# A change to a kernel

A Trainium2 kernel in raw Bass. Each change is traced through the code before it is run; then its result is given, and at the end why.

## The inputs

From the reference program:

~~~python
kernel_name = 'mk_gps_d1_gnn_r8_3eda02'
~~~

The reference program's inputs, by name, type and shape:

~~~text
x: float32 [6250, 256]
src: int32 [200000]
dst: int32 [200000]
L0_gnn_W: float32 [256, 256]
L0_gnn_att_src: float32 [8, 32]
L0_gnn_att_dst: float32 [8, 32]
L0_gnn_bias: float32 [256]
L0_mix_Wqkv: float32 [768, 256]
L0_mix_bqkv: float32 [768]
L0_mix_Wproj: float32 [256, 256]
L0_mix_bproj: float32 [256]
L0_mix_temperature: float32 [1, 8, 1, 1]
L0_ffn_gate_w: float32 [256, 16]
L0_ffn_gate_b: float32 [16]
L0_ffn_w1: float32 [16, 256, 512]
L0_ffn_b1: float32 [16, 512]
L0_ffn_w2: float32 [16, 512, 256]
L0_ffn_b2: float32 [16, 256]
L0_ffn_gamma: float32 [256]
L0_ffn_beta: float32 [256]
~~~

## The kernel

This version passes the check below. Parts that the changes do not touch are left out, as marked.

~~~python
from contextlib import ExitStack
import concourse.bass as bass
from concourse import mybir
F32 = mybir.dt.float32
BF16 = mybir.dt.bfloat16
I32 = mybir.dt.int32
U32 = mybir.dt.uint32
ALU = mybir.AluOpType
ACT = mybir.ActivationFunctionType
AXX = mybir.AxisListType.X
RMAX = bass.bass_isa.ReduceOp.max
P = 128
N = 6250
E = 200000
D = 256
H = 8
C = D // H
T = 50
NFULL = N // P
NREST = N - NFULL * P
# ... lines 21 to 28 stand in the diff
FEAT = (DIAGS - 1) * C
FCH = FEAT // P
UNITS = H + 1
WRAP = C + DIAGS - 1
NEXP, FF = 16, 512
SLOT_ROWS = 2 * P
# ... lines 35 to 40 left out
LN_EPS = 1e-5
# ... lines 42 to 44 left out
SCALE = float(C) ** 0.25
SLOPE = 0.2
PAD_DST = 1 << 20
# ... lines 48 to 53 stand in the diff
    eng.wait_ge(sem, value)
# ... lines 55 to 60 left out
def ring(eng, count, slots, body):
    for j in range(slots):
        body(j, j)
    with eng.Fori(1, count // slots) as i:
        for j in range(slots):
            body(i * slots + j, j)
# ... lines 67 to 70 left out
def moments(dve, mv, st):
    m, v = mv[:, :, 0], mv[:, :, 1]
    dve.tensor_tensor(m, st[:, :, 1], st[:, :, 4], ALU.subtract)
    dve.tensor_tensor(st[:, :, 0], st[:, :, 2], st[:, :, 5], ALU.add)
    dve.drain()
    dve.tensor_tensor(v, m, m, ALU.mult)
    dve.drain()
    dve.tensor_scalar(v, v, 0.25, None, ALU.mult)
    dve.tensor_tensor(m, st[:, :, 1], st[:, :, 4], ALU.add)
    dve.drain()
    dve.scalar_tensor_tensor(out=v, in0=st[:, :, 0], scalar=1.0 / D, in1=v, op0=ALU.mult, op1=ALU.add)
    dve.tensor_scalar(m, m, 0.5, None, ALU.mult)
    dve.drain()
def bcast_rows(ap, n):
    return ap.unsqueeze(0).broadcast_to([P, n])
def gps_layer(nc, x, src, dst, gnn_W, att_src, att_dst, gnn_bias, Wqkv, bqkv, Wproj, bproj, temperature,
              gate_w, gate_b, w1, b1, w2, b2, gamma, beta, out):
    top = ExitStack()
    def sb(name, shape, dt=F32, ctx=None):
        return (ctx or top).enter_context(nc.sbuf_tensor(name, shape, dt))
    def ps(name, shape, ctx):
        return ctx.enter_context(nc.psum_tensor(name, shape, F32))
    def sem(name, ctx=None):
        return (ctx or top).enter_context(nc.semaphore(name))
    with top:
        node_rows = nc.dram_tensor("node_rows", (T * P, ROW), F32).ap()
        qn_dram = nc.dram_tensor("qn_dram", (T * P, D), F32).ap()
        src_pad = nc.dram_tensor("src_pad", (CHUNKS, CHUNK), I32).ap()
        dst_pad = nc.dram_tensor("dst_pad", (CHUNKS, CHUNK), I32).ap()
        slot_x = nc.dram_tensor("slot_x", ((SPARE + 1) * SLOT_ROWS, D), F32).ap()
        slot_y = nc.dram_tensor("slot_y", (SLOT_TILES * SLOT_ROWS, D), F32).ap()
        gram_dram = nc.dram_tensor("gram_dram", (H, C, 2 * C), F32).ap()
        sums_dram = nc.dram_tensor("sums_dram", (2, D), F32).ap()
        b1_cols = nc.dram_tensor("b1_cols", (NEXP, P, FF // P), F32).ap()
        resid = sb("resid", [P, T, D])
        ident = sb("ident", [P, P])
# ... lines 107 to 114 left out
        b_gnn = sb("b_gnn", [P, D])
        acc = sb("acc", [P, T, ROW])
        early = ExitStack()
# ... lines 118 to 140 left out
        with ExitStack() as c:
# ... lines 142 to 144 left out
            gw_t = sb("gw_t", [P, 2, D], ctx=c)
# ... lines 146 to 153 stand in the diff
            b1_t = sb("b1_t", [P, NEXP * FF // P], ctx=c)
            st6 = sb("st6", [P, T, 6], ctx=c)
            pt = [ps(f"s1_pt{i}", [P, 512], c) for i in range(2)]
            pw = ps("s1_pw", [P, 512], c)
# ... lines 158 to 165 left out
            scratch_out = sem("scratch_out", c)
# ... lines 167 to 172 left out
            var_ready = sem("var_ready", c)
            std_ready = sem("std_ready", c)
# ... lines 175 to 184 left out
            def _(sp):
# ... lines 186 to 190 left out
                sp.dma_start(resid[0:NREST, NFULL, :], x[NFULL * P:N, :]).then_inc(x_rest_in, 16)
# ... lines 192 to 203 left out
                full = E // CHUNK
                rest = E - full * CHUNK
# ... lines 206 to 215 stand in the diff
            @block.gpsimd
            def _(pool):
                pool.memset(ident[:], 0.0)
# ... lines 219 to 231 left out
            def _(dve):
                dve.memset(resid[:, NFULL:T, :], 0.0).then_inc(x_zeroed, 1)
                dve.memset(att_bd[:], 0.0).then_inc(att_zeroed, 1)
                dve.memset(pad_s[:], 0).then_inc(pads_set, 1)
                dve.memset(pad_i[:], PAD_DST).then_inc(pads_set, 1)
                dve.memset(zrow[:], 0.0).then_inc(pads_set, 1)
# ... lines 238 to 246 left out
                for t in range(T):
                    if t % (NFULL // 4) == 0 and t < NFULL:
                        dve.wait_ge(x_in[t // (NFULL // 4)], 16)
# ... lines 250 to 254 left out
                dve.tensor_scalar(rstd[:], mv[:, :, 1], LN_EPS, None, ALU.add).then_inc(var_ready, 1)
# ... lines 256 to 301 left out
        with ExitStack() as c:
# ... lines 303 to 410 left out
                def body(t, s):
                    pe.wait_ge(xt_ready, t + 1)
                    wait(pe, row_ready, t)
                    wait(pe, qkv_taken, t)
                    for o, lo, hi in ((p_row[:, 0:W_Q], 0, W_Q), (p_qk[:], W_Q, W_Q + 2 * D), (p_v[:, 0:D], W_Q + 2 * D, W_Q + 3 * D)):
                        for kc in range(2):
                            mm = pe.matmul(o, xt[s][:, kc, :], w_cat[:, kc, lo:hi], start=(kc == 0), stop=(kc == 1))
                    mm.then_inc(projected, 1)
                    if not (isinstance(t, int) and t == T - 1):
                        turn(t + 1, 1 - s)
                    if not (isinstance(t, int) and t < 2):
                        sums(t - 2, s)
# ... lines 423 to 496 left out
            def _(pool):
                def body(t, s):
                    pool.wait_ge(k_ready, t + 1)
                    wait(pool, q_out[s], (t - s) * 8)
                    pool.tensor_tensor(qst[s][:].rearrange("p (h e) -> p h e", h=H), qk[s][:, 0:D].rearrange("p (h e) -> p h e", h=H),
                                       inv[s][:, 0:H].unsqueeze(2).broadcast_to([P, H, C]), ALU.mult).then_inc(q_ready, 1)
                    wait(pool, summed, t - 1)
                    for u in range(KV_UNITS, H):
                        products(pool, feat[s][:, u, :], kk[s], u)
                    tail = tail1[s][:, :, 0:HT].rearrange("p g (j a i) -> p g j a i", j=4, a=2)
                    k4 = kk[s][:].rearrange("p (g j) e -> p g j e", g=2)
                    pool.tensor_tensor(tail[:, :, :, 0, :], k4[:, :, :, 0:C], k4[:, :, :, DIAGS - 1:WRAP], ALU.mult)
                    pool.tensor_copy(tail[:, :, :, 1, :], k4[:, :, :, 0:C]).then_inc(pool_feats, 1)
                pairs(pool, T, body)
            @block.sync
            def _(sp):
                def body(t, s):
                    sp.wait_ge(row_ready, t + 1)
                    sp.dma_start(node_rows[bass.ts(t, P), :], row[s][:]).then_inc(row_out[s], 16)
                    sp.wait_ge(q_ready, t + 1)
                    sp.dma_start(qn_dram[bass.ts(t, P), :], qst[s][:]).then_inc(q_out[s], 16)
                pairs(sp, T, body)
                for s in range(2):
                    sp.wait_ge(row_out[s], T // 2 * 16)
# ... lines 521 to 529 stand in the diff
            ci = sb("ci", [1, CHUNKS], I32, ctx=c)
            cf = sb("cf", [1, CHUNKS], ctx=c)
            scol = sb("scol", [P, G4], ctx=c)
            cmp = sb("cmp", [P, G4, CHUNKS], ctx=c)
            ccol = sb("ccol", [P, G4], ctx=c)
# ... lines 535 to 550 stand in the diff
            gcol_in = sem("gcol_in", c)
# ... lines 552 to 554 left out
            b_ready = sem("b_ready", c)
            b_turned = sem("b_turned", c)
            rows_in = [sem(f"rows_in{i}", c) for i in range(G4)]
# ... lines 558 to 564 left out
            def _(sp):
# ... lines 566 to 576 left out
                gt, st = gram_dram.tensor, sums_dram.tensor
# ... lines 578 to 589 left out
            def _(pool):
                pool.iota(ci[:], [[1, CHUNKS]], base=0, channel_multiplier=0).then_inc(chunk_nr, 1)
                pool.wait_ge(gmax_part, 1)
# ... lines 593 to 599 stand in the diff
                dve.tensor_reduce(gmax[:], a_s[:].rearrange("p t h -> p h t"), AXX, ALU.max).then_inc(gmax_part, 1)
                dve.wait_ge(first_in, 16)
                dve.wait_ge(chunk_nr, 1)
                dve.tensor_scalar(fd[:], fd[:], P.bit_length() - 1, None, ALU.arith_shift_right)
# ... lines 604 to 609 left out
                dve.tensor_tensor(fdf[:], fdf[:], cf[:], ALU.add).then_inc(g_ready, 1)
                dve.wait_ge(g_spread, 1)
                for g in range(G4):
                    dve.tensor_scalar(cmp[:, g, 1:CHUNKS], p_g[:, 1:CHUNKS], scol[:, g:g + 1], None, ALU.is_le)
                dve.drain()
                dve.tensor_reduce(ccol[:], cmp[:, :, 1:CHUNKS], AXX, ALU.add)
# ... lines 616 to 623 stand in the diff
                dve.drain()
                dve.scalar_tensor_tensor(out=adm[:, :, H:2 * H], in0=shift[:], scalar=SLOPE, in1=shift[:], op0=ALU.mult, op1=ALU.max)
                dve.drain()
                for part in range(3):
                    dve.tensor_copy(adm_parts[:, :, part, :], adm[:])
                    dve.drain()
                    if part < 2:
                        dve.tensor_tensor(adm[:], adm[:], adm_parts[:, :, part, :], ALU.subtract)
# ... lines 632 to 646 stand in the diff
                                  sum_sb[:].rearrange("p (h e) -> p h e", h=H), SCALE ** 4 * C_COEF, None, ALU.mult)
                dve.tensor_tensor(mix_w[:, :, :, 0], gcol[:], coef[:].unsqueeze(1).broadcast_to([P, H, FCH]), ALU.mult)
# ... lines 649 to 653 left out
            def _(pe):
                pe.wait_ge(g_ready, 1)
# ... lines 656 to 676 stand in the diff
            qq = sb("qq", [P, H, WRAP], ctx=c)
# ... lines 678 to 683 left out
            p_m = [ps(f"p_m{i}", [P, 512], c) for i in range(2)]
# ... lines 685 to 688 left out
            q_in = sem("q_in", c)
            q_doubled = sem("q_doubled", c)
# ... lines 691 to 695 left out
            yt_in_psum = sem("yt_in_psum", c)
# ... lines 697 to 703 stand in the diff
            sel_wide = sem("sel_wide", c)
# ... lines 705 to 708 left out
            weight_ready = sem("weight_ready", c)
            msg_ready = sem("msg_ready", c)
# ... lines 711 to 717 stand in the diff
                with eng.Fori(1, T) as i:
                    for k in range(OCT):
                        body(i * OCT + k, k, i, i - 1)
                for k in range(OCT):
                    body(T * OCT + k, k, None, T - 1)
                with eng.Fori(T + 1, STEPS // OCT) as i:
                    for k in range(OCT):
                        body(i * OCT + k, k, None, None)
            def units(k):
                return (H - 1, H) if k == OCT - 1 else (k,)
            def pe_st(j):
# ... lines 729 to 760 stand in the diff
                def take(n, u):
                    act.wait_ge(feat_turned, n + 1)
                    wait(act, feat_t_used, n - 2)
# ... lines 764 to 781 stand in the diff
            def _(dve):
                def select(s, j):
                    wait(dve, sel_wide, s - 1)
                    wait(dve, sel_turned, s - 1)
                    for u in range(TC):
# ... lines 787 to 791 left out
                def accumulate(s, j, b):
                    a = acc[:, bass.ds(b, 1), :].rearrange("p a f -> p (a f)")
                    dve.wait_ge(msg_summed, s + 1)
                    dve.tensor_tensor(a, a, p_m[j % 2][:, 0:ROW], ALU.add).then_inc(acc_added, 1)
                def query(k, tile, last):
                    if last is not None and k == 1:
# ... lines 798 to 801 left out
                        dve.tensor_tensor(yn[:].rearrange("p (h e) -> p h e", h=H), y3[:, :, 1:V1],
                                          ry[:].unsqueeze(2).broadcast_to([P, H, C]), ALU.mult).then_inc(y_taken, 1)
# ... lines 804 to 809 left out
                    if tile is not None:
                        if k == 0:
                            dve.wait_ge(q_in, tile * 16 + 16)
                            dve.tensor_copy(qq[:, :, 0:C], qs[:].rearrange("p (h e) -> p h e", h=H))
                            dve.tensor_copy(qq[:, :, C:WRAP], qs[:].rearrange("p (h e) -> p h e", h=H)[:, :, 0:WRAP - C]).then_inc(q_doubled, 1)
# ... lines 815 to 818 left out
                def body(s, k, tile, last):
# ... lines 820 to 831 stand in the diff
                    dve.tensor_tensor(l[:], l[:], pe3[:, :, H:2 * H], ALU.subtract).then_inc(logit_ready, 1)
                    if not (isinstance(s, int) and s < 2):
# ... lines 834 to 841 stand in the diff
                    dve.drain()
                    accumulate(s, s % R, block_of(s))
                dve.drain()
            @block.tensor
            def _(pe):
                def turn(s, j):
                    pe.wait_ge(sel_ready, s + 1)
                    wait(pe, sel_t_ready, s)
                    for u in range(TC):
                        mm = pe.transpose(pe_st(j)[:, u * P:(u + 1) * P], sel_bf[j % 2][:, u, :], ident_bf[:])
                    mm.then_inc(sel_turned, 1)
                def block_of(s):
                    return pe.value_load(blk_row[0:1, bass.ds(s, 1)], min_val=0, max_val=T - 1)
                def spread(s, j, b):
                    wait(pe, logit_ready, s)
                    pe.wait_ge(sel_t_ready, s + 1)
                    for u in range(TC):
                        for part in range(3):
                            mm = pe.matmul(p_e(j)[:, u * 2 * H:(u + 1) * 2 * H], sel_t[j % 2][:, u * P:(u + 1) * P],
                                           adm_parts[:, bass.ds(b, 1), part, :].rearrange("p a f -> p (a f)"), start=(part == 0), stop=(part == 2))
                    mm.then_inc(dst_spread, 1)
                def aggregate(s, j):
                    wait(pe, acc_added, s - 1)
# ... lines 865 to 871 stand in the diff
                    wait(pe, feat_t_ready, n if u == 0 else n - 1)
                    for m in range(FCH):
                        mm = pe.transpose(p_ft[u % 2][:, m * P:(m + 1) * P], feat[u % 3][:, m * P:(m + 1) * P], ident[:])
                    mm.then_inc(feat_turned, 1)
                def sum_features(tile, u):
# ... lines 877 to 880 left out
                    for m in range(FCH):
# ... lines 882 to 885 left out
                        mm = pe.matmul(o, feat_t[u % 3][:, m * P:(m + 1) * P], w, start=False, stop=(u == H and m == FCH - 1),
                                       skip_group_check=True)
                    mm.then_inc(feat_t_used, 1)
                def body(s, k, tile, last):
# ... lines 890 to 894 left out
                    if last is not None:
                        if k == 0:
                            sum_features(last, H)
                        if k == 2:
                            pe.wait_ge(y_taken, last + 1)
                            wait(pe, mix_added, last)
                            for m in range(2):
                                mm = pe.transpose(p_o[:, m * P:(m + 1) * P], yn[:, m * P:(m + 1) * P], ident[:])
                            mm.then_inc(yt_in_psum, 1)
                        if k == 4:
                            pe.wait_ge(yt_ready, last + 1)
                            for m in range(2):
                                mm = pe.matmul(p_o[:, 0:D], yt[:, m * P:(m + 1) * P], wp_t[:, m, :], start=(m == 0), stop=(m == 1))
                            mm.then_inc(mix_ready, 1)
# ... lines 909 to 923 left out
        PHASES, TP = 5, T // 5
        xl = acc[:, :, 0:D]
        top_w = sb("top_w", [P, T, 2], ctx=late)
        places = sb("places", [P, 2, T], I32, ctx=late)
# ... lines 928 to 932 left out
        with ExitStack() as c:
# ... lines 934 to 939 left out
            std_ready = sem("m_std_ready", c)
# ... lines 941 to 973 left out
            scaled = sem("scaled", c)
            biased = sem("biased", c)
            xl_ready = sem("xl_ready", c)
# ... lines 977 to 985 left out
            places_ready = sem("places_ready", c)
            ends_ready = sem("ends_ready", c)
            padded = sem("padded", c)
            sent = sem("sent", c)
            ecol_ready = sem("ecol_ready", c)
            erow_in_psum = sem("erow_in_psum", c)
# ... lines 992 to 997 stand in the diff
                sp.dma_start(gb[:], bcast_rows(gate_b, NEXP)).then_inc(w_in, 16)
# ... lines 999 to 1001 left out
                for e in range(NEXP):
                    n = sp.value_load(offs_i[0:1, e:e + 1], min_val=e * EXP_TILES * SLOT_ROWS, max_val=e * EXP_TILES * SLOT_ROWS + N)
                    sp.dma_start(slot_x[bass.ds(n, SLOT_ROWS), :].rearrange("(p a) f -> p a f", p=P), zpad[:]).then_inc(padded, 16)
# ... lines 1005 to 1040 stand in the diff
                dve.tensor_scalar(offs[:], iota_row[:, 0:NEXP], float(EXP_TILES * SLOT_ROWS), None, ALU.mult)
# ... lines 1042 to 1048 stand in the diff
                    dve.tensor_tensor(lgt[:, span, :], p_l[ph % 2][:, 0:PC].rearrange("p (t e) -> p t e", e=NEXP),
                                      gb[:].unsqueeze(1).broadcast_to([P, TP, NEXP]), ALU.add).then_inc(logits_taken, 1)
# ... lines 1051 to 1059 left out
                    for k in range(2):
                        dve.tensor_tensor(oh[k][:, span, :], idf[:, span, k:k + 1].broadcast_to([P, TP, NEXP]),
                                          iota_row[:, 0:NEXP].unsqueeze(1).broadcast_to([P, TP, NEXP]), ALU.is_equal)
                    dve.drain()
# ... lines 1064 to 1069 stand in the diff
                    dve.tensor_tensor_scan(run[:].rearrange("p e t -> p (e t)"), keep[:].rearrange("p e t -> p (e t)"),
                                           toe[:].rearrange("p e t -> p (e t)"), 0.0, ALU.mult, ALU.add)
# ... lines 1072 to 1079 left out
                    for k in range(2):
                        dve.tensor_tensor(oh_pos[k][:], oh[k][:, span, :], pos[:], ALU.mult)
                    dve.drain()
                    for k in range(2):
# ... lines 1084 to 1089 stand in the diff
                dve.drain()
# ... lines 1091 to 1123 left out
                dve.tensor_scalar(ecol[:, 1:2], begin[:], float(SPARE), None, ALU.add).then_inc(ecol_ready, 1)
# ... lines 1125 to 1146 left out
            def _(act):
                def body(u, s):
# ... lines 1149 to 1157 stand in the diff
            @block.tensor
            def _(pe):
                def turn(u, s):
                    pe.wait_ge(xl_ready, 2 * u + 2)
                    wait(pe, xt_ready, u - 1)
                    for a in range(2):
                        for k in range(2):
                            mm = pe.transpose(p_x[s][:, (2 * a + k) * P:(2 * a + k + 1) * P], xl[:, 2 * u + a, k * P:(k + 1) * P], ident[:])
                    mm.then_inc(x_turned, 1)
                def gate(u, s):
                    pe.wait_ge(xt_ready, u + 1)
                    if u % (TP // 2) == 0:
                        wait(pe, logits_taken, u // (TP // 2) - 1)
                    for a in range(2):
                        t = 2 * u + a
                        col = t % TP * NEXP
                        for k in range(2):
                            mm = pe.matmul(p_l[t // TP % 2][:, col:col + NEXP], xt[s][:, (2 * a + k) * P:(2 * a + k + 1) * P], gw[:, k, :],
                                           start=(k == 0), stop=(k == 1))
                    mm.then_inc(logits, 1)
                def rank(ph):
                    pe.wait_ge(tri_ready, 1)
                    pe.wait_ge(cnt_ready, ph + 1)
                    wait(pe, places_ready, ph - 1)
                    c2 = cnt[:].rearrange("p t e -> p (t e)")
                    pe.matmul(p_r[ph % 2][:, 0:PC], tri[:], c2, start=True, stop=True)
# ... lines 1184 to 1194 stand in the diff
                for k in range(2):
                    mm = pe.matmul(p_e[0:1, k * P:(k + 1) * P], ecol[:, k:k + 1], ident[:], start=True, stop=True)
                mm.then_inc(erow_in_psum, 1)
            @block.gpsimd
# ... lines 1199 to 1215 stand in the diff
            HALVES = SLOT_ROWS // P
# ... lines 1217 to 1240 left out
            def _(sp):
                def body(t, s):
                    e = sp.value_load(exp_row[0:1, bass.ds(t, 1)], min_val=0, max_val=NEXP - 1)
                    q = sp.value_load(tile_row[0:1, bass.ds(t, 1)], min_val=0, max_val=SPARE)
                    wait(sp, x_turned, t - WR + 1)
                    sp.dma_start(xs[s][:], slot_x[bass.ts(q, SLOT_ROWS), :].rearrange("(p a) f -> p a f", a=HALVES)).then_inc(x_in[s], 16)
                    wait(sp, y_ready, t - WR + 1)
                    sp.dma_start(wa[s][:], w1v[:, bass.ds(e, 1), :, :].rearrange("k a c f -> k (a c) f")).then_inc(w_in[s], 16)
                    sp.dma_start(ba[s][:], b1_cols[bass.ds(e, 1), :, :].rearrange("a p c -> p (a c)")).then_inc(w_in[s], 16)
                    sp.dma_start(wb[s][:], w2v[:, bass.ds(e, 1), :, :].rearrange("k a c f -> k (a c) f")).then_inc(w_in[s], 16)
                    sp.dma_start(bb[s][:], b2[bass.ds(e, 1), :].broadcast_to([P, D])).then_inc(w_in[s], 16)
# ... lines 1252 to 1255 left out
            def _(pe):
                def turn(t, s):
                    pe.wait_ge(x_in[s], (t - s) * (16 // WR) + 16)
                    wait(pe, xt_ready, t)
                    for k in range(2):
                        for a in range(HALVES):
                            mm = pe.transpose(p_x[:, k * SLOT_ROWS + a * P:k * SLOT_ROWS + (a + 1) * P],
# ... lines 1263 to 1281 left out
                def body(t, s):
                    first(t, s)
                    if not (isinstance(t, int) and t == SLOT_TILES - 1):
                        turn(t + 1, (s + 1) % WR)
                    if not (isinstance(t, int) and t == 0):
                        second(t - 1, (s - 1) % WR)
# ... lines 1288 to 1292 left out
                def body(t, s):
                    act.wait_ge(hidden, t + 1)
                    act.wait_ge(w_in[s], w_loaded(t, s))
                    wait(act, y_in_psum, t - 1)
                    for m in range(KF):
                        a = act.activation(ht[s % 2][:, m, :], p_h[s % 2][:, m * SLOT_ROWS:(m + 1) * SLOT_ROWS], ACT.Relu, bias=ba[s][:, m:m + 1])
                    a.then_inc(ht_ready, 1)
# ... lines 1300 to 1306 left out
                def body(t, s):
                    if not (isinstance(t, int) and t >= SLOT_TILES - 2):
                        turned(t + 2, (s + 2) % WR)
                    dve.wait_ge(y_in_psum, t + 1)
                    dve.wait_ge(w_in[s], w_loaded(t, s))
                    wait(dve, y_out[s % 2], (t - s % 2) * 8)
                    dve.tensor_tensor(ysb[s % 2][:], p_y[s % 2][:].rearrange("p (a f) -> p a f", a=HALVES),
                                      bb[s][:].unsqueeze(1).broadcast_to([P, HALVES, D]), ALU.add).then_inc(y_ready, 1)
# ... lines 1315 to 1319 left out
                def body(t, s):
                    pool.wait_ge(y_ready, t + 1)
                    pool.dma_start(slot_y[bass.ts(t, SLOT_ROWS), :].rearrange("(p a) f -> p a f", a=HALVES), ysb[s][:]).then_inc(y_out[s], 16)
# ... lines 1323 to 1419 left out
~~~

## The check

Each version is built for the chip and then run in the instruction-level simulator with its race detector on. The run must end, and the outputs must be finite and agree with the reference within bounds. A version can fail by a data race, a semaphore race, a deadlock, NaN or inf, wrong values, a read of memory that it has not written, or a refusal by the build. The simulator fills memory that was never written with NaN and refuses most reads of bytes that still belong to an earlier tile.

## Change 1, to the kernel above

~~~diff
--- before.py
+++ after.py
@@ -21,8 +21,8 @@
 BLOCKS = -(-N // P)
 TILES_PER_CHUNK = 4
 CHUNK = TILES_PER_CHUNK * P
-CHUNKS = -(-E // CHUNK)
-STEPS = CHUNKS + BLOCKS
+CHUNKS = 392
+STEPS = CHUNKS + BLOCKS - 1
 ROW = D + H
 V1 = C + 1
 DIAGS = C // 2 + 1
@@ -48,6 +48,7 @@
 R = 4
 OCT = 8
 assert STEPS % OCT == 0 and STEPS // OCT > T + 1 and OCT % R == 0
+assert CHUNKS * CHUNK >= E and CHUNKS == OCT * (T - 1)
 def wait(eng, sem, value):
     if isinstance(value, int) and value <= 0:
         return
@@ -146,8 +147,8 @@
             att_bd = sb("att_bd", [P, 2, 2 * H], ctx=c)
             zrow = sb("zrow", [P, D], ctx=c)
             temp_b = sb("temp_b", [P, H], ctx=c)
-            pad_i = sb("pad_i", [P, CHUNKS * CHUNK - E], I32, ctx=c)
-            pad_s = sb("pad_s", [P, CHUNKS * CHUNK - E], I32, ctx=c)
+            pad_i = sb("pad_i", [P, CHUNK], I32, ctx=c)
+            pad_s = sb("pad_s", [P, CHUNK], I32, ctx=c)
             iota_i = sb("iota_i", [P, P], I32, ctx=c)
             iota_ci = sb("iota_ci", [P, 1], I32, ctx=c)
             b1_raw = sb("b1_raw", [NEXP * FF // P, P], ctx=c)
@@ -206,10 +207,11 @@
                 for lst, pad, pads in ((src, src_pad, pad_s), (dst, dst_pad, pad_i)):
                     sp.dma_start(pad[0:full, :], lst[0:full * CHUNK].rearrange("(a b) -> a b", b=CHUNK)).then_inc(scratch_out, 16)
                     sp.dma_start(pad[full:full + 1, 0:rest], lst[full * CHUNK:E].unsqueeze(0)).then_inc(scratch_out, 16)
-                    sp.dma_start(pad[full:full + 1, rest:CHUNK], pads[0:1, :]).then_inc(scratch_out, 16)
+                    sp.dma_start(pad[full:full + 1, rest:CHUNK], pads[0:1, 0:CHUNK - rest]).then_inc(scratch_out, 16)
+                    sp.dma_start(pad[full + 1:CHUNKS, :], pads[0:CHUNKS - full - 1, :]).then_inc(scratch_out, 16)
                 sp.dma_start(slot_x[SPARE * SLOT_ROWS:(SPARE + 1) * SLOT_ROWS, :].rearrange("(t p) f -> p t f", p=P),
                              zrow[:].unsqueeze(1).broadcast_to([P, SLOT_ROWS // P, D])).then_inc(scratch_out, 16)
-                sp.wait_ge(scratch_out, 7 * 16)
+                sp.wait_ge(scratch_out, 9 * 16)
                 sp.wait_ge(copied, len(turns) + 1)
                 sp.dma_start(b1_cols.rearrange("e p c -> p e c"), b1_t[:].rearrange("p (e c) -> p e c", e=NEXP)).then_inc(b1_out, 16)
                 sp.wait_ge(b1_out, 16)
@@ -521,9 +523,11 @@
                     sp.wait_ge(q_out[s], T // 2 * 16)
         G4 = 4
         SP_ = G4 * P
-        src_t = sb("src_t", [P, SP_, TILES_PER_CHUNK], I32, ctx=early)
         dst_t = sb("dst_t", [P, SP_, TILES_PER_CHUNK], ctx=early)
         blk_row = sb("blk_row", [1, SP_], I32, ctx=early)
+        slot_row = sb("slot_row", [1, SP_], I32, ctx=early)
+        need_row = sb("need_row", [1, SP_], I32, ctx=early)
+        first_row = sb("first_row", [1, CHUNKS], I32, ctx=early)
         with ExitStack() as c:
             fd = sb("fd", [1, CHUNKS], I32, ctx=c)
             fdf = sb("fdf", [1, CHUNKS], ctx=c)
@@ -535,16 +539,18 @@
             bcol = sb("bcol", [P, G4], ctx=c)
             b128 = sb("b128", [P, G4], ctx=c)
             cidx = sb("cidx", [P, G4], I32, ctx=c)
-            s_rows = [sb(f"s_rows{i}", [P, CHUNK], I32, ctx=c) for i in range(G4)]
+            quad = sb("quad", [P, G4], I32, ctx=c)
+            slotcol = sb("slotcol", [P, G4], ctx=c)
+            needcol = sb("needcol", [P, G4], ctx=c)
             d_rows = [sb(f"d_rows{i}", [P, CHUNK], I32, ctx=c) for i in range(G4)]
-            s_f = sb("s_f", [P, CHUNK], ctx=c)
             d_f = sb("d_f", [P, CHUNK], ctx=c)
             gmax = sb("gmax", [P, H], ctx=c)
             gmax_all = sb("gmax_all", [P, H], ctx=c)
             shift = sb("shift", [P, T, H], ctx=c)
             p_g = ps("p_g", [P, 512], c)
             p_b = ps("p_b", [P, 512], c)
-            p_s = ps("p_s", [P, 512], c)
+            p_slot = ps("p_slot", [P, 512], c)
+            p_need = ps("p_need", [P, 512], c)
             p_d = ps("p_d", [P, 512], c)
             first_in = sem("first_in", c)
             sums_out = sem("sums_out", c)
@@ -593,7 +599,6 @@
                 pool.partition_all_reduce(gmax_all[:], gmax[:], P, RMAX).then_inc(gmax_ready, 1)
                 pool.wait_ge(b_ready, 1)
                 for g in range(G4):
-                    pool.indirect_dma_start(s_rows[g][:], None, src_pad, bass.IndirectOffsetOnAxis(ap=cidx[:, g:g + 1], axis=0)).then_inc(rows_in[g], 16)
                     pool.indirect_dma_start(d_rows[g][:], None, dst_pad, bass.IndirectOffsetOnAxis(ap=cidx[:, g:g + 1], axis=0)).then_inc(rows_in[g], 16)
             @block.vector
             def _(dve):
@@ -616,8 +621,15 @@
                 dve.drain()
                 dve.tensor_copy(cidx[:], ccol[:])
                 dve.tensor_tensor(bcol[:], scol[:], ccol[:], ALU.subtract)
-                dve.drain()
-                dve.tensor_scalar(b128[:], bcol[:], float(P), None, ALU.mult).then_inc(b_ready, 1)
+                dve.tensor_scalar(needcol[:], ccol[:], 1.0, None, ALU.add)
+                dve.tensor_copy(first_row[:], fdf[:])
+                dve.drain()
+                dve.tensor_scalar(quad[:], cidx[:], R.bit_length() - 1, None, ALU.arith_shift_right)
+                dve.tensor_scalar(b128[:], bcol[:], float(P), None, ALU.mult)
+                dve.drain()
+                dve.tensor_copy(slotcol[:], quad[:])
+                dve.drain()
+                dve.scalar_tensor_tensor(out=slotcol[:], in0=slotcol[:], scalar=-float(R), in1=ccol[:], op0=ALU.mult, op1=ALU.add).then_inc(b_ready, 1)
                 dve.wait_ge(gmax_ready, 1)
                 dve.tensor_tensor(shift[:], adm[:, :, 0:H], gmax_all[:].unsqueeze(1).broadcast_to([P, T, H]), ALU.add)
                 dve.memset(acc[:], 0.0)
@@ -632,15 +644,15 @@
                         dve.drain()
                 dve.wait_ge(b_turned, 1)
                 dve.tensor_scalar(blk_row[:], p_b[0:1, :], float(T - 1), None, ALU.min)
+                dve.tensor_copy(slot_row[:], p_slot[0:1, :])
+                dve.tensor_copy(need_row[:], p_need[0:1, :])
                 for g in range(G4):
-                    dve.wait_ge(rows_in[g], 32)
+                    dve.wait_ge(rows_in[g], 16)
                     wait(dve, rows_turned, g)
-                    dve.tensor_copy(s_f[:], s_rows[g][:])
                     dve.tensor_copy(d_f[:], d_rows[g][:])
                     dve.drain()
                     dve.tensor_scalar(d_f[:], d_f[:], b128[:, g:g + 1], None, ALU.subtract).then_inc(rows_ready, 1)
                     dve.wait_ge(rows_turned, g + 1)
-                    dve.tensor_copy(src_t[:, g * P:(g + 1) * P, :].rearrange("p s u -> p u s"), p_s[:].rearrange("p (u s) -> p u s", u=4))
                     dve.tensor_copy(dst_t[:, g * P:(g + 1) * P, :].rearrange("p s u -> p u s"), p_d[:].rearrange("p (u s) -> p u s", u=4)).then_inc(lists_ready, 1)
                 dve.wait_ge(gcol_in, (4 * FCH + 5) * 16)
                 dve.tensor_scalar(vsum_w[:].rearrange("p (h e) -> p h e", h=H)[:, :, 1:V1],
@@ -656,21 +668,23 @@
                 pe.matmul(p_g[:, 0:CHUNKS], ones[0:1, :], fdf[:], start=True, stop=True).then_inc(g_spread, 1)
                 pe.wait_ge(b_ready, 1)
                 for g in range(G4):
-                    mm = pe.matmul(p_b[0:1, g * P:(g + 1) * P], bcol[:, g:g + 1], ident[:], start=True, stop=True)
+                    for bank, col in ((p_b, bcol), (p_slot, slotcol), (p_need, needcol)):
+                        mm = pe.matmul(bank[0:1, g * P:(g + 1) * P], col[:, g:g + 1], ident[:], start=True, stop=True)
                 mm.then_inc(b_turned, 1)
                 for g in range(G4):
                     pe.wait_ge(rows_ready, g + 1)
                     wait(pe, lists_ready, g)
-                    for bank, f in ((p_s, s_f), (p_d, d_f)):
-                        for u in range(TILES_PER_CHUNK):
-                            mm = pe.transpose(bank[:, u * P:(u + 1) * P], f[:, u * P:(u + 1) * P], ident[:])
+                    d3 = d_f[:].rearrange("c (p u) -> c u p", u=TILES_PER_CHUNK)
+                    for u in range(TILES_PER_CHUNK):
+                        mm = pe.transpose(p_d[:, u * P:(u + 1) * P], d3[:, u, :], ident[:])
                     mm.then_inc(rows_turned, 1)
         TC = TILES_PER_CHUNK
         with ExitStack() as c:
             idx = [sb(f"idx{i}", [P, TC], I32, ctx=c) for i in range(R)]
-            msg = [sb(f"msg{i}", [P, TC, ROW], ctx=c) for i in range(R)]
+            rows_g = sb("rows_g", [P, R, TC, ROW], ctx=c)
+            msg = [sb(f"msg{i}", [P, TC, ROW], ctx=c) for i in range(2)]
             sel_bf = [sb(f"sel_bf{i}", [P, TC, P], BF16, ctx=c) for i in range(2)]
-            sel = [sb(f"sel{i}", [P, TC * P], ctx=c) for i in range(R)]
+            sel = [sb(f"sel{i}", [P, TC * P], ctx=c) for i in range(2)]
             sel_t = [sb(f"sel_t{i}", [P, TC * P], BF16, ctx=c) for i in range(2)]
             lg = [sb(f"lg{i}", [P, TC, H], ctx=c) for i in range(2)]
             qs = sb("qs", [P, D], ctx=c)
@@ -697,7 +711,8 @@
             yt_ready = sem("yt_ready", c)
             mix_ready = sem("mix_ready", c)
             mix_added = sem("mix_added", c)
-            idx_ready = sem("idx_ready", c)
+            idx_in = [sem(f"idx_in{i}", c) for i in range(R)]
+            chunks_in = sem("chunks_in", c)
             gather_opened = sem("gather_opened", c)
             gathered = [sem(f"gathered{i}", c) for i in range(R)]
             sel_ready = sem("sel_ready", c)
@@ -711,7 +726,6 @@
             msg_summed = sem("msg_summed", c)
             acc_added = sem("acc_added", c)
             block = c.enter_context(nc.Block())
-            AHEAD = R - 1
             def rounds(eng, body):
                 for k in range(OCT):
                     body(k, k, 0, None)
@@ -729,32 +743,55 @@
                 return p_st[:, (j % 2) * TC * P:(j % 2 + 1) * TC * P]
             def p_e(j):
                 return p_eb[:, (j % 2) * TC * 2 * H:(j % 2 + 1) * TC * 2 * H]
+            def chunk_in(ch, j):
+                return (ch - j) * (16 * TC // R) + 16 * TC
             @block.gpsimd
             def _(pool):
-                def body(s, j):
-                    wait(pool, msg_summed, s - (R - 1))
-                    pool.wait_ge(idx_ready, s + 1)
+                def last_use(ch):
+                    return pool.value_load(first_row[0:1, bass.ds(ch - (R - 1), 1)], min_val=1, max_val=STEPS)
+                def body(ch, j, done):
+                    if done is not None:
+                        pool.wait_ge(msg_ready, done)
+                    pool.wait_ge(idx_in[j], (ch - j) * (16 // R) + 16)
                     pool.sem_inc(gather_opened, 1)
                     for u in range(TC):
-                        pool.indirect_dma_start(msg[j][:, u, :], None, node_rows,
+                        pool.indirect_dma_start(rows_g[:, j, u, :], None, node_rows,
                                                 bass.IndirectOffsetOnAxis(ap=idx[j][:, u:u + 1], axis=0)).then_inc(gathered[j], 16)
-                ring(pool, STEPS, R, body)
+                    if not (isinstance(ch, int) and ch == 0):
+                        k = (j - 1) % R
+                        pool.wait_ge(gathered[k], chunk_in(ch - 1, k))
+                        pool.sem_inc(chunks_in, 1)
+                for j in range(R):
+                    body(j, j, None)
+                with pool.Fori(1, CHUNKS // R) as i:
+                    done = [last_use(i * R + j) for j in range(R)]
+                    for j in range(R):
+                        body(i * R + j, j, done[j])
+                pool.wait_ge(gathered[R - 1], chunk_in(CHUNKS - 1, R - 1))
+                pool.sem_inc(chunks_in, 1)
             @block.sync
             def _(sp):
-                sp.dma_start(qs[:], qn_dram[0:P, :]).then_inc(q_in, 16)
-                with sp.Fori(1, T) as t:
-                    sp.wait_ge(q_doubled, t)
+                def body(ch, j):
+                    if not (isinstance(ch, int) and ch < R):
+                        sp.wait_ge(gathered[j], chunk_in(ch - R, j))
+                    sp.dma_start(idx[j][:], src_pad[bass.ds(ch, 1), :].rearrange("a (p u) -> (a p) u", u=TC)).then_inc(idx_in[j], 16)
+                def query(t):
+                    wait(sp, q_doubled, t)
                     sp.dma_start(qs[:], qn_dram[bass.ts(t, P), :]).then_inc(q_in, 16)
+                query(0)
+                for j in range(OCT):
+                    body(j, j % R)
+                query(1)
+                with sp.Fori(1, CHUNKS // OCT) as i:
+                    for j in range(OCT):
+                        body(i * OCT + j, j % R)
+                    query(i + 1)
             @block.scalar
             def _(act):
-                def index(s, j):
-                    if not (isinstance(s, int) and s < R):
-                        act.wait_ge(gathered[j], (s - j) * (16 * TC // R))
-                    act.copy(idx[j][:], src_t[:, bass.ds(s, 1), :].rearrange("p s u -> p (s u)")).then_inc(idx_ready, 1)
                 def widen(s, j):
                     act.wait_ge(sel_ready, s + 1)
-                    wait(act, msg_summed, s - (R - 1))
-                    act.copy(sel[j][:], sel_bf[j % 2][:].rearrange("p u d -> p (u d)")).then_inc(sel_wide, 1)
+                    wait(act, msg_summed, s - 1)
+                    act.copy(sel[j % 2][:], sel_bf[j % 2][:].rearrange("p u d -> p (u d)")).then_inc(sel_wide, 1)
                     act.wait_ge(sel_turned, s + 1)
                     wait(act, dst_spread, s - 1)
                     act.copy(sel_t[j % 2][:], pe_st(j)).then_inc(sel_t_ready, 1)
@@ -764,18 +801,16 @@
                     act.copy(feat_t[u % 3][:], p_ft[u % 2][:]).then_inc(feat_t_ready, 1)
                 def body(s, k, tile, last):
                     j = k % R
-                    index(s + AHEAD, (j + AHEAD) % R)
                     widen(s + 1, (j + 1) % R)
+                    wait(act, msg_summed, s - 1)
                     act.wait_ge(logit_ready, s + 1)
-                    act.activation(msg[j][:, :, D:ROW], lg[j % 2][:], ACT.Exp).then_inc(weight_ready, 1)
+                    act.activation(msg[j % 2][:, :, D:ROW], lg[j % 2][:], ACT.Exp).then_inc(weight_ready, 1)
                     if last is not None and k == 3:
                         act.wait_ge(yt_in_psum, last + 1)
                         act.copy(yt[:], p_o[:, 0:D]).then_inc(yt_ready, 1)
                     if tile is not None:
                         for u in units(k):
                             take(tile * UNITS + u, u)
-                for s in range(AHEAD):
-                    index(s, s)
                 widen(0, 0)
                 rounds(act, body)
             @block.vector
@@ -820,12 +855,15 @@
                     j = k % R
                     if not (isinstance(s, int) and s < 2):
                         b = block_of(s - 2)
+                    slot = dve.value_load(slot_row[0:1, bass.ds(s, 1)], min_val=0, max_val=R - 1)
+                    need = dve.value_load(need_row[0:1, bass.ds(s, 1)], min_val=1, max_val=CHUNKS)
+                    g3 = rows_g[:, bass.ds(slot, 1), :, :].rearrange("p a u f -> p (a u) f")
                     select(s + 1, j + 1)
-                    dve.wait_ge(gathered[j], (s - j) * (16 * TC // R) + 16 * TC)
                     dve.wait_ge(dst_spread, s + 1)
+                    dve.wait_ge(chunks_in, need)
                     pe3 = p_e(j).rearrange("p (u a) -> p u a", u=TC)
                     l = lg[j % 2]
-                    dve.tensor_tensor(l[:], msg[j][:, :, D:ROW], pe3[:, :, 0:H], ALU.add)
+                    dve.tensor_tensor(l[:], g3[:, :, D:ROW], pe3[:, :, 0:H], ALU.add)
                     dve.drain()
                     dve.scalar_tensor_tensor(out=l[:], in0=l[:], scalar=SLOPE, in1=l[:], op0=ALU.mult, op1=ALU.max)
                     dve.drain()
@@ -834,8 +872,8 @@
                         accumulate(s - 2, j - 2, b)
                     query(k, tile, last)
                     dve.wait_ge(weight_ready, s + 1)
-                    m4 = msg[j][:, :, 0:D].rearrange("p u (h e) -> p u h e", h=H)
-                    dve.tensor_tensor(m4, m4, msg[j][:, :, D:ROW].unsqueeze(3).broadcast_to([P, TC, H, C]), ALU.mult).then_inc(msg_ready, 1)
+                    m4 = msg[j % 2][:, :, 0:D].rearrange("p u (h e) -> p u h e", h=H)
+                    dve.tensor_tensor(m4, g3[:, :, 0:D].rearrange("p u (h e) -> p u h e", h=H), msg[j % 2][:, :, D:ROW].unsqueeze(3).broadcast_to([P, TC, H, C]), ALU.mult).then_inc(msg_ready, 1)
                 select(0, 0)
                 rounds(dve, body)
                 for s in (STEPS - 2, STEPS - 1):
@@ -865,7 +903,7 @@
                     pe.wait_ge(msg_ready, s + 1)
                     pe.wait_ge(sel_wide, s + 1)
                     for u in range(TC):
-                        mm = pe.matmul(p_m[j % 2][:, 0:ROW], sel[j][:, u * P:(u + 1) * P], msg[j][:, u, :], start=(u == 0), stop=(u == TC - 1))
+                        mm = pe.matmul(p_m[j % 2][:, 0:ROW], sel[j % 2][:, u * P:(u + 1) * P], msg[j % 2][:, u, :], start=(u == 0), stop=(u == TC - 1))
                     mm.then_inc(msg_summed, 1)
                 def turn_features(n, u):
                     pe.wait_ge(feat_ready, n + 1)
@@ -992,6 +1030,8 @@
             block = c.enter_context(nc.Block())
             PC = TP * NEXP
             GT = 5
+            GROUPS = TP // GT
+            AHEAD = 3
             @block.sync
             def _(sp):
                 sp.dma_start(gw[:], gate_w.rearrange("(c k) e -> k c e", k=P)).then_inc(w_in, 16)
@@ -1005,36 +1045,38 @@
                 sp.wait_ge(padded, NEXP * 16)
             @block.vector
             def _(dve):
-                def scale(g):
-                    a4 = acc[:, bass.ts(g, GT), 0:D].rearrange("p t (h e) -> p t h e", h=H)
-                    dve.tensor_tensor(a4, a4, acc[:, bass.ts(g, GT), D:ROW].unsqueeze(3).broadcast_to([P, GT, H, C]), ALU.mult).then_inc(scaled, 1)
-                def add(g):
-                    r = resid[:, bass.ts(g, GT), :]
-                    dve.wait_ge(biased, g + 1)
-                    dve.scalar_tensor_tensor(out=r, in0=acc[:, bass.ts(g, GT), 0:D], scalar=0.0, in1=r, op0=ALU.max, op1=ALU.add)
-                    dve.drain()
-                    for k in range(GT):
-                        dve.bn_stats(st[:, bass.ds(g * GT + k, 1), :], resid[:, bass.ds(g * GT + k, 1), :])
+                def scale(ph):
+                    for g in range(ph * GROUPS, (ph + 1) * GROUPS):
+                        a4 = acc[:, g * GT:(g + 1) * GT, 0:D].rearrange("p t (h e) -> p t h e", h=H)
+                        dve.tensor_tensor(a4, a4, acc[:, g * GT:(g + 1) * GT, D:ROW].unsqueeze(3).broadcast_to([P, GT, H, C]), ALU.mult).then_inc(scaled, 1)
+                def residual(ph):
+                    for g in range(ph * GROUPS, (ph + 1) * GROUPS):
+                        r = resid[:, g * GT:(g + 1) * GT, :]
+                        dve.wait_ge(biased, g + 1)
+                        dve.scalar_tensor_tensor(out=r, in0=acc[:, g * GT:(g + 1) * GT, 0:D], scalar=0.0, in1=r, op0=ALU.max, op1=ALU.add)
+                    dve.drain()
+                    for t in range(ph * TP, (ph + 1) * TP):
+                        dve.bn_stats(st[:, t, :], resid[:, t, :])
+                    if ph + AHEAD < PHASES:
+                        scale(ph + AHEAD)
+                    dve.drain()
+                    span = slice(ph * TP, (ph + 1) * TP)
+                    moments(dve, ag[:, span, :], st[:, span, :])
+                    dve.tensor_scalar(rs[:, span], ag[:, span, 1], LN_EPS, None, ALU.add).then_inc(var_ready, 1)
+                def norm(ph):
+                    span = slice(ph * TP, (ph + 1) * TP)
+                    dve.wait_ge(std_ready, ph + 1)
+                    dve.reciprocal(rs[:, span], rs[:, span])
+                    dve.drain()
+                    for t in range(ph * TP, (ph + 1) * TP):
+                        dve.tensor_scalar(xl[:, t, :], resid[:, t, :], ag[:, t, 0:1], rs[:, t:t + 1], ALU.subtract, ALU.mult).then_inc(xl_ready, 1)
                 w = acc[:, :, D:ROW]
                 dve.tensor_scalar(w, w, TINY, None, ALU.max)
                 dve.drain()
                 dve.reciprocal(w, w)
                 dve.drain()
-                scale(0)
-                scale(1)
-                with dve.Fori(0, T // GT - 2) as g:
-                    add(g)
-                    scale(g + 2)
-                add(T // GT - 2)
-                add(T // GT - 1)
-                dve.drain()
-                moments(dve, ag, st)
-                dve.tensor_scalar(rs[:], ag[:, :, 1], LN_EPS, None, ALU.add).then_inc(var_ready, 1)
-                dve.wait_ge(std_ready, 1)
-                dve.reciprocal(rs[:], rs[:])
-                dve.drain()
-                for t in range(T):
-                    dve.tensor_scalar(xl[:, t, :], resid[:, t, :], ag[:, t, 0:1], rs[:, t:t + 1], ALU.subtract, ALU.mult).then_inc(xl_ready, 1)
+                for ph in range(AHEAD):
+                    scale(ph)
                 dve.memset(zpad[:], 0.0)
                 dve.memset(keep[:], 1.0)
                 dve.memset(zf[:], 0.0)
@@ -1042,7 +1084,7 @@
                 dve.drain()
                 dve.memset(keep[:, :, 0:1], 0.0)
                 dve.wait_ge(w_in, 64)
-                for ph in range(PHASES):
+                def choose(ph):
                     tiles = range(ph * TP, (ph + 1) * TP)
                     span = slice(ph * TP, (ph + 1) * TP)
                     dve.wait_ge(logits, (ph + 1) * TP // 2)
@@ -1064,6 +1106,8 @@
                     dve.tensor_tensor(cnt[:], oh[0][:, span, :], oh[1][:, span, :], ALU.add)
                     dve.drain()
                     dve.tensor_tensor(cnt[:], cnt[:], valid[:, span].unsqueeze(2).broadcast_to([P, TP, NEXP]), ALU.mult).then_inc(cnt_ready, 1)
+                def place(ph):
+                    span = slice(ph * TP, (ph + 1) * TP)
                     dve.wait_ge(ranked, ph + 1)
                     dve.tensor_copy(toe[:].rearrange("p e t -> p t e"), p_r[ph % 2][:, PC:2 * PC].rearrange("p (t e) -> p t e", e=NEXP))
                     dve.drain()
@@ -1084,6 +1128,15 @@
                         dve.tensor_reduce(placef[:, k, span], oh_pos[k][:], AXX, ALU.add)
                     dve.drain()
                     dve.tensor_copy(places[:, :, span], placef[:, :, span]).then_inc(places_ready, 1)
+                for ph in range(PHASES + 1):
+                    if ph < PHASES:
+                        residual(ph)
+                    if ph:
+                        choose(ph - 1)
+                    if ph < PHASES:
+                        norm(ph)
+                    if ph:
+                        place(ph - 1)
                 dve.tensor_copy(offs_i[:], offs[0:1, :]).then_inc(ends_ready, 1)
                 dve.tensor_tensor(top_w[:, :, 1:2], top8[:, :, 1:2], top8[:, :, 0:1], ALU.subtract).then_inc(tops, 1)
                 dve.tensor_scalar(tf[:], iota_row[:, 0:NEXP], -float(EXP_TILES * SLOT_ROWS), None, ALU.mult)
@@ -1149,9 +1202,11 @@
                     act.wait_ge(x_turned, u + 1)
                     wait(act, logits, u - 1)
                     act.copy(xt[s][:], p_x[s][:]).then_inc(xt_ready, 1)
-                act.wait_ge(var_ready, 1)
-                act.sqrt(rs[:], rs[:]).then_inc(std_ready, 1)
                 for u in range(T // 2):
+                    if u % (TP // 2) == 0:
+                        ph = u // (TP // 2)
+                        act.wait_ge(var_ready, ph + 1)
+                        act.sqrt(rs[:, ph * TP:(ph + 1) * TP], rs[:, ph * TP:(ph + 1) * TP]).then_inc(std_ready, 1)
                     body(u, u % 2)
                 act.wait_ge(tops, 1)
                 act.activation(top_w[:, :, 1:2], top_w[:, :, 1:2], ACT.Exp).then_inc(exps, 1)
@@ -1184,11 +1239,12 @@
                     pe.matmul(p_r[ph % 2][:, PC:2 * PC], ones[:], c2, start=True, stop=True).then_inc(ranked, 1)
                 pe.wait_ge(w_in, 64)
                 for u in range(T // 2):
+                    if u % (TP // 2) == 0 and u:
+                        gate(u - 1, (u - 1) % 2)
+                        rank(u // (TP // 2) - 1)
                     turn(u, u % 2)
-                    if u:
+                    if u % (TP // 2):
                         gate(u - 1, (u - 1) % 2)
-                    if u % (TP // 2) == 3 and u > TP // 2:
-                        rank(u // (TP // 2) - 1)
                 gate(T // 2 - 1, (T // 2 - 1) % 2)
                 rank(PHASES - 1)
                 pe.wait_ge(ecol_ready, 1)
@@ -1199,17 +1255,22 @@
             def _(pool):
                 pool.affine_select(out=tri[:], in_=ones[:], compare_op=ALU.is_ge, fill=0.0, base=-1,
                                    pattern=[[1, P]], channel_multiplier=-1).then_inc(tri_ready, 1)
-                for g in range(T // GT):
-                    a = acc[:, g * GT:(g + 1) * GT, 0:D]
-                    pool.wait_ge(scaled, g + 1)
-                    pool.tensor_tensor(a, a, b_gnn[:].unsqueeze(1).broadcast_to([P, GT, D]), ALU.add).then_inc(biased, 1)
-                for t in range(BLOCKS):
-                    if t % TP == 0:
-                        pool.wait_ge(places_ready, t // TP + 1)
-                    n = P if t < NFULL else NREST
-                    for k in range(2):
-                        pool.indirect_dma_start(slot_x, bass.IndirectOffsetOnAxis(ap=places[0:n, k, t:t + 1], axis=0),
-                                                xl[0:n, t, :], None).then_inc(sent, 16)
+                def bias(ph):
+                    for g in range(ph * GROUPS, (ph + 1) * GROUPS):
+                        a = acc[:, g * GT:(g + 1) * GT, 0:D]
+                        pool.wait_ge(scaled, g + 1)
+                        pool.tensor_tensor(a, a, b_gnn[:].unsqueeze(1).broadcast_to([P, GT, D]), ALU.add).then_inc(biased, 1)
+                for ph in range(AHEAD):
+                    bias(ph)
+                for ph in range(PHASES):
+                    if ph + AHEAD < PHASES:
+                        bias(ph + AHEAD)
+                    pool.wait_ge(places_ready, ph + 1)
+                    for t in range(ph * TP, min((ph + 1) * TP, BLOCKS)):
+                        n = P if t < NFULL else NREST
+                        for k in range(2):
+                            pool.indirect_dma_start(slot_x, bass.IndirectOffsetOnAxis(ap=places[0:n, k, t:t + 1], axis=0),
+                                                    xl[0:n, t, :], None).then_inc(sent, 16)
                 pool.wait_ge(sent, 2 * BLOCKS * 16)
         with ExitStack() as c:
             KF = FF // P
~~~

### Trace

1. Hunks in order.
 - Constants: CHUNKS 392, STEPS = CHUNKS + BLOCKS - 1, and a new assert.
 - `pad_i`, `pad_s` become [128, 512]; each list gets an extra padding DMA; `scratch_out` target 9*16.
 - `src_t` goes; `slot_row`, `need_row`, `first_row` arrive.
 - Plan stage: `s_rows`, `s_f`, `p_s` go; `quad`, `slotcol`, `needcol`, `p_slot`, `p_need` arrive; the `rows_in` target is 16; the transposes of `d_f` take every fourth element.
 - Main stage: `rows_g` holds four chunk slots; `msg` and `sel` shrink to two buffers; `idx_ready` becomes `idx_in[4]` plus `chunks_in`.
 - Pool gathers once per chunk. SP loads `idx` and also issues the `qs` loads. ACT loses `index`. DVE reads `rows_g` at a register slot.
 - MoE stage: residual, norm, choose and place run per phase; ACT, PE and Pool orders change to match.

2. Constants. 200000 = 390*512 + 320, so full = 390 and rest = 320. BLOCKS = 49 and STEPS = 392 + 48 = 440, as before with 391 + 49. 440 % 8 = 0, 55 > 51, 392 = 8*49: the asserts hold. Row 390 receives 320 list words and 192 pads; row 391 receives `pads[0:1, :]`. Four DMAs per list and one for `slot_x` make 9 increments of 16. All bytes of both padded lists are written.

3. Does the all-padding chunk 391 upset the merge? Its first destination is 1<<20, block 8192, so `fdf[391]` far exceeds any step number, unless the unseen lines 604-609 clamp it. `ccol` then peaks at 390 and chunk 391 is never chosen. `first_row` is read only up to index 391 - 3 = 388, so that large entry never reaches the `max_val=STEPS` load.

4. Plan columns. `ccol` counts chunks c >= 1 whose `fdf[c]` = c + (block of its first destination) is at most the step; `bcol` = step - `ccol`. `quad` = `cidx` >> 2, since 4.bit_length() - 1 = 2, and `slotcol` = `ccol` - 4*`quad`, in 0..3. `needcol` = `ccol` + 1. Drains separate each producer from its reader, and `b_ready` rides the last instruction. The five PSUM tensors take five banks. `d3[:, u, :]` takes d_f[c, 4p+u], matching idx[p, u] = src_pad[ch, 4p+u]. The edge order agrees on both sides.

5. Is a gather slot overwritten early? Gather ch reuses the slot of chunk ch - 4. `pool.wait_ge(msg_ready, done)` has done = first_row[ch-3], the first step that uses chunk ch-3, so all steps on chunk ch-4 have finished their multiply. `msg_ready` is attached to the last read of `g3`. The slot is free by then.

6. Gather semaphores. For ch = 4m + j, `chunk_in` gives 64m + 64, all four gathers of 16. SP waits for that before refilling `idx[j]`, and Pool waits `idx_in[j]` >= 16m + 16 before the next gather of the slot, so only one generation is in flight per semaphore. The Trainium skill's DMA page says only the full increment shows that data landed; these waits use full counts. DVE sees the data through `chunks_in`, raised after Pool's wait.

7. Two-deep `msg` and `sel`. The Exp at step s follows `wait(act, msg_summed, s - 1)`, so step s-2's matmuls are finished; widening s+1 waits for `msg_summed` >= s, so step s-1 is finished. No overwrite appears. Whether PE's order fits the tighter widen wait depends on lines 890-894, left out.

8. Now SP's order, which interleaves two streams. SP issues query(0), idx 0..7, query(1), then for i = 1..48: idx 8i..8i+7, query(i+1). That is 50 queries, the right number. Can an idx load hold back a query that DVE needs?
 - DVE at step 8t, k = 0, runs `dve.wait_ge(q_in, tile * 16 + 16)` with tile = t. It needs query(t), and this stands before the step's `msg_ready` increment. So `msg_ready` cannot exceed 8t until query(t) is loaded.
 - query(t) stands on SP behind idx 8t-1. That load first waits for gather 8t-5 to land.
 - Gather 8t-5 waits for `msg_ready` >= first_row[8t-8] = 8t - 8 + B, with B the block of chunk 8t-8's first destination.
 - Progress therefore needs 8t - 8 + B <= 8t, that is B <= 8.

9. First trips. t = 1 needs gather 3, which has no done wait. t = 2: idx 15 waits on gather 11, done = first_row[8] = 8 + B; with destinations spread evenly (4096 edges / 32 per node = node 128) B is 0 or 1, so 8 or 9 against an available 16. These pass.

10. A later trip. Chunks advance by about one block every eight (391 chunks over 49 blocks). t = 12: chunk 88 starts at edge 45056, about node 1408, block 10 or 11. Gather 91 waits for `msg_ready` >= 98 or 99. DVE stands at step 96 waiting for `q_in` >= 208, and `msg_ready` is 96. SP stands no further than idx 95, which waits for `gathered[3]` of chunk 91, ahead of query(12). Pool stands at or before gather 91. None can move. With even destinations the stop may already come at t = 10 or 11.

11. Could the input avoid it? The seen lines do not show the draw of `dst`. The last case, t = 49, needs chunk 384 (edge 196608 of 200000) to begin in block 8 or lower, so nearly all edges would have to reach the first 1152 of 6250 nodes. The block merge relies on sorted destinations across 49 blocks; such a skew is implausible. The old SP program held only query loads, and the old index copies followed steps rather than chunks, so this cycle is new.

12. MoE stage. At u = 5 PE does gate(4), rank(0), turn(5). DVE runs residual(1), choose(0), norm(1), place(0). rank(0) needs `cnt_ready` 1 from choose(0), which needs gate(4); turn(5) needs norm(1), and ACT's second sqrt needs `var_ready` 2 from residual(1). place(0) needs rank(0). No cycle. Pool's bias(3) precedes its `places_ready` 1 wait, and bias(4) follows place(0), well before residual(4). The scatters of a phase touch only normalised rows of that phase.

13. Weighing. The padding, plan columns, slot reuse and MoE order trace cleanly. The SP stream does not: query(t) waits behind an idx load whose gather needs steps beyond 8t, and step 8t needs query(t). It follows from program order and counts, on every schedule, once destinations pass block 8. The forecast is a hang of SP, Pool and DVE, with ACT and PE starved behind them, about a fifth of the way through the edge loop.

Verdict before the run: it deadlocks (chance of passing: 4 in 100).

### Result

The version deadlocked.

~~~text
DeadlockException: Deadlock detected!
simulate(): machine quiescent with 7 timeline(s) still parked — deadlock:
  Core 0: DVE waits for SP, SP waits for PL, PL waits for DVE.
  The program has branches, so an instruction said to be still to come may never run.
  Core 0: DVE is stuck at I-2589 (TensorCopy, kernel.py:848): q_in (Sem160) is 160 and must be >= 176. SP I-1565 (DMACopy, kernel.py:780) adds 16 on each pass of its loop, and SP is stuck in that loop at I-10348.
  Core 0: SP is stuck at I-10348 (FusedRegOps, just before kernel.py:777): gathered3 (Sem180) is 1152 and must be >= 1216. PL I-1444 (DMACopy, kernel.py:758) adds 16 on each pass of its loop, and PL is stuck in that loop at I-1441; 3 more instructions would add to it.
  Core 0: PL is stuck at I-1441 (EventSemaphore, just before kernel.py:758): msg_ready (Sem188) is 80 and must be >= 81. DVE I-2599 (TensorTensor, kernel.py:876) adds 1 on each pass of its loop, and DVE is stuck in that loop at I-2589; 23 more instructions would add to it.
  Core 0: ACT is stuck at I-1694 (RegisterAlu, just before kernel.py:801): feat_turned (Sem163) is 90 and must be >= 91. PE I-5251 (Matmult, kernel.py:912) adds 1 on each pass of its loop, and PE is stuck in that loop at I-5247; 8 more instructions would add to it.
  Core 0: PE is stuck at I-5247 (EventSemaphore, just before kernel.py:912): qfeat_ready (Sem162) is 90 and must be >= 91. DVE I-2597 (TensorTensor, kernel.py:298) adds 1 on each pass of its loop, and DVE is stuck in that loop at I-2589; 8 more instructions would add to it.
~~~

## Trying a fix

Step 8 found it, at t = 10: DVE lacks `q_in` 176 with `msg_ready` 80; SP holds idx 79 until `gathered3` reaches 1216, chunk 75; Pool needs first_row[72] = 81. Queries must leave the chunk-paced stream; ACT, paced by steps, can issue them for any destination spread.

~~~diff
--- before.py
+++ after.py
@@ -776,15 +776,9 @@
                         sp.wait_ge(gathered[j], chunk_in(ch - R, j))
                     sp.dma_start(idx[j][:], src_pad[bass.ds(ch, 1), :].rearrange("a (p u) -> (a p) u", u=TC)).then_inc(idx_in[j], 16)
-                def query(t):
-                    wait(sp, q_doubled, t)
-                    sp.dma_start(qs[:], qn_dram[bass.ts(t, P), :]).then_inc(q_in, 16)
-                query(0)
                 for j in range(OCT):
                     body(j, j % R)
-                query(1)
                 with sp.Fori(1, CHUNKS // OCT) as i:
                     for j in range(OCT):
                         body(i * OCT + j, j % R)
-                    query(i + 1)
             @block.scalar
             def _(act):
@@ -802,4 +796,7 @@
                 def body(s, k, tile, last):
                     j = k % R
+                    if tile is not None and k == 0:
+                        wait(act, q_doubled, tile)
+                        act.dma_start(qs[:], qn_dram[bass.ts(tile, P), :]).then_inc(q_in, 16)
                     widen(s + 1, (j + 1) % R)
                     wait(act, msg_summed, s - 1)
~~~

ACT issues query t at the top of step 8t. Its `q_doubled` wait concerns step 8(t-1), which DVE has passed, so SP's idx waits no longer hold back `q_in`. Tiles 0 to 49 still give 50 loads, each ordered after the previous copy. No buffer is added. The remaining risk lies in the unrun later edge steps, a left-out user of `gather_opened`, and the reordered MoE stage; a pass is likely. Chance of passing: 83 in 100.

The patched version passed the check.

The pass confirms that the cycle is cured, and that the later edge steps and the MoE stage complete under the check; the patched version was not run on a chip. "Queries must leave the chunk-paced stream" is too strong: an earlier place on SP can suit one destination spread, though with the single `qs` buffer no fixed place suits all. Given up is the early query load: it is issued at step 8t rather than after the copy of step 8(t-1).

## Why change 1 failed

The deciding rule, that a wait holds back everything later in one engine's stream, comes from the code and the message. Before the change SP carried query loads alone, and ACT's index copies followed steps, so no query stood behind a gather. A chip should hang too (not run): the Trainium skill's page on debugging hangs names unsatisfiable semaphore waits as a cause.

The trace in hindsight. Steps 8 and 10 decided it and hold: step 8 with its order and the bound B <= 8, step 10 with the worked trip and its allowance of "t = 10 or 11". The run stopped at t = 10, step 80 of 440, close to the fifth forecast in step 13.

The doubt of step 11 about the unprinted draw of `dst` is settled: chunk 72 begins in block 9. Step 7 rested on left-out PE lines; the failing run showed only that 80 steps got past them, and the patched version completes the rest. The MoE stage of step 12 was not reached in the failing run; the patched version leaves those lines alone and passed.

To carry over. When loads with different consumers are merged into one engine's instruction stream, compare how far each needs the consumer to have advanced. A wait on later progress must not stand ahead of a load that this same progress needs, and the check must use the largest lag over all trips, not only the first trip's.
